# A change to a kernel

A Trainium2 kernel in raw Bass. Each change is traced through the code before it is run; then its result is given, and at the end why.

## The inputs

From the reference program:

~~~python
kernel_name = 'mk_cond_resid_d2_seqx_r4_969e3c'
~~~

The reference program's inputs, by name, type and shape:

~~~text
x: float32 [2, 1024, 256]
fside_Bx8_0: float32 [2, 8]
condB_sharedgateprob: float32 [2]
itok_B_0_2: int32 [2]
L0_cond_Wg: float32 [8, 256, 1024]
L0_cond_Wu: float32 [8, 256, 1024]
L0_cond_Wd: float32 [8, 1024, 256]
L0_cond_Sg: float32 [256, 1024]
L0_cond_Su: float32 [256, 1024]
L0_cond_Sd: float32 [1024, 256]
L1_cond_W1: float32 [256, 64]
L1_cond_b1: float32 [64]
L1_cond_v: float32 [64]
~~~

## The kernel

This version passes the check below. Parts that the changes do not touch are left out, as marked.

~~~python
from contextlib import ExitStack
from math import prod
import concourse.bass as bass
from concourse import mybir
F32 = mybir.dt.float32
F32R = mybir.dt.float32r
I32 = mybir.dt.int32
ALU = mybir.AluOpType
ACT = mybir.ActivationFunctionType
AX_X = mybir.AxisListType.X
P = 128
BANK = 512
# ... lines 13 to 16 left out
def cond_resid_kernel(nc, x, fside, shared_gate, prompt_type, Wg, Wu, Wd, Sg, Su, Sd, W1, b1, v, out):
    B, S, D = x.shape
    E, _, F = Wg.shape
    A = W1.shape[1]
    KD = D // P
    NT = S // BANK
    NJ = S // P
    NEXP = E + 1
    FT = F // P
    CHUNK = 4
# ... lines 27 to 30 left out
    HB = LAG + 1
    RING = 6
    RAWS = 2
# ... lines 34 to 40 stand in the diff
        for k, n in enumerate(numbers):
            turn_of.setdefault(n, k)
            groups.append((b, n, k == 0, k == len(numbers) - 1))
# ... lines 44 to 55 left out
    for n in range(3, NU):
        at = n - 3
        if n >= RING:
            at = max(first_group[n] - 7 + min(turn_of[n], CHUNK - 1), max(round_at) + 1, final_group[n - RING])
# ... lines 60 to 63 left out
    acc_of_b = [acc_before[end_of_b[b]] + 1 for b in range(B)]
    x_dram = x.rearrange("b (h j p) d -> b h p j d", p=P, j=PIECE)
    out_dram = out.rearrange("b (h j p) d -> b h p j d", p=P, j=PIECE)
    with ExitStack() as ctx:
        base = (nc.sbuf_base + 511) // 512 * 512
        cursor = [base]
        def place(name, shape, dt, offset):
            return nc.alloc_sbuf_tensor_at(name, shape, dt, offset=offset)
        def sb(name, shape, dt=F32):
            offset = cursor[0]
            cursor[0] += (prod(shape[1:]) * 4 + 31) // 32 * 32
            return place(name, shape, dt, offset)
        def bank(name):
            return ctx.enter_context(nc.psum_tensor(name, [P, BANK], F32))
        def sem(name):
            return ctx.enter_context(nc.semaphore(name))
        xT = sb("xT", [P, B, KD, S])
        l1_at = []
# ... lines 82 to 116 left out
        w_before = sb("w_before", [P, B])
        w_after = sb("w_after", [P, B])
        w_self = sb("w_self", [P, B])
# ... lines 120 to 128 stand in the diff
        ident = sb("ident", [P, P])
        before = sb("before", [P, P])
        after = sb("after", [P, P])
# ... lines 132 to 177 stand in the diff
        v_ps = [bank(f"v_ps{i}") for i in range(2)]
        x_loaded = [[sem(f"x_loaded{b}{i}") for i in range(NJ // PIECE)] for b in range(B)]
        gates_loaded = sem("gates_loaded")
        l1_loaded = sem("l1_loaded")
# ... lines 182 to 214 left out
        h_done = [sem(f"h_done{t}") for t in range(NT)]
        h_hi_done = [sem(f"h_hi_done{t}") for t in range(NT)]
        h_split = [sem(f"h_split{t}") for t in range(NT)]
        down_done = [sem(f"down_done{t}") for t in range(NT)]
        acc_read = [sem(f"acc_read{t}") for t in range(NT)]
        attn_done = sem("attn_done")
        tanh_done = sem("tanh_done")
# ... lines 222 to 225 left out
        col_ready = sem("col_ready")
        row_done = sem("row_done")
        row_copied = sem("row_copied")
        row_edges = sem("row_edges")
        blk_done = sem("blk_done")
        max_done = sem("max_done")
# ... lines 232 to 240 stand in the diff
        stored = sem("stored")
        DVE_L1 = {}
        def dve_steps(b, *names):
            for name in names:
                DVE_L1[name, b] = len(DVE_L1) + 1
        HEAD = 2
# ... lines 247 to 270 stand in the diff
        def x_source(b, q):
            if q in SQ:
                return s_tmp[SQ[q]][:]
            t, k = BLOCK[q]
            return xT[:, b, k, t * BANK:(t + 1) * BANK] if b else acc[k][t][:]
# ... lines 276 to 294 left out
        def _(sp):
# ... lines 296 to 298 left out
            for i in range(NJ // PIECE):
                sp.wait_ge(x_loaded[0][i], 16)
            load_gu(sp, 1)
            sp.dma_start(probs[:], fside.unsqueeze(0).broadcast_to([P, B, E])).then_inc(gates_loaded, 16)
            sp.dma_start(sg[:], shared_gate.unsqueeze(0).broadcast_to([P, B])).then_inc(gates_loaded, 16)
            load_d(sp, 0)
            for i in range(NJ // PIECE):
# ... lines 306 to 314 stand in the diff
                sp.wait_ge(d_split, (m - RAWS + 1) * PAIR)
                load_d(sp, m)
            for b in range(B):
                for i in range(NJ // PIECE):
                    sp.wait_ge(out_done, b * NJ + (i + 1) * PIECE)
                    sp.dma_start(out_dram[b, i], x_nat[:, b, i * PIECE:(i + 1) * PIECE, :]).then_inc(stored, 16)
            sp.wait_ge(stored, 16 * B * NJ // PIECE)
        @block.gpsimd
        def _(pool):
            steps = [0]
            t_steps = [0]
            def const(ins):
                steps[0] += 1
                ins.then_inc(const_step, 1)
                pool.wait_ge(const_step, steps[0])
# ... lines 330 to 334 left out
            nc.gpsimd.memset(ones[:], 1.0).then_inc(ones_ready, 1)
            pool.wait_ge(ones_ready, 2)
            nc.gpsimd.affine_select(out=ident[:], in_=ones[:], compare_op=ALU.is_equal, fill=0.0, base=0,
                                    pattern=[[1, P]], channel_multiplier=-1).then_inc(ident_ready, 1)
            def split(src, hi, lo, n, hi_done, hi_count, lo_done):
                nc.gpsimd.tensor_tensor(hi, src, zero[:, 0:1].unsqueeze(2).broadcast_to([P, n, P]),
                                        ALU.add).then_inc(hi_done, 1)
                pool.wait_ge(hi_done, hi_count)
                nc.gpsimd.tensor_tensor(lo, src, hi.bitcast(F32), ALU.subtract).then_inc(lo_done, 1)
# ... lines 344 to 350 left out
            def split_d(n):
# ... lines 352 to 356 left out
                nc.gpsimd.tensor_tensor(wd_hi[:, n % RING, :], raw_d[:, s, j, :], zero[:, 0:1].broadcast_to([P, D]),
                                        ALU.add).then_inc(d_hi_done, 1)
                pool.wait_ge(d_hi_done, n + 1)
                nc.gpsimd.tensor_tensor(wd_lo[:, n % RING, :], raw_d[:, s, j, :], wd_hi[:, n % RING, :].bitcast(F32),
                                        ALU.subtract).then_inc(d_split, 1)
            def combine_pair(m):
# ... lines 363 to 372 left out
                combine(s, slice(0, P))
                split(w[:, 3:8, :], hi[:, 2:NP, :], lo[:, 2:NP, :], NP - 2, gu_hi_done, 1, gu_split)
                combine(s, slice(P, PAIR * P))
            def constants():
# ... lines 377 to 393 stand in the diff
                const(nc.gpsimd.tensor_scalar(w_before[:], is_post[:], -1.0, 1.0, ALU.mult, ALU.add))
                const(nc.gpsimd.tensor_scalar(w_after[:], is_pre[:], -1.0, 1.0, ALU.mult, ALU.add))
                const(nc.gpsimd.tensor_tensor(w_self[:], is_pre[:], is_post[:], ALU.add))
                for flag, w in ((f_before, w_before), (f_after, w_after), (f_self, w_self)):
# ... lines 398 to 401 left out
            def masks(b):
                one = slice(b, b + 1)
                const(nc.gpsimd.tensor_scalar(cnt[:, b, :], pos[:], cnt_slope[:, one], cnt_rest[:, one],
                                              ALU.mult, ALU.add))
                const(nc.gpsimd.tensor_scalar(mask[:, b, :], ident[:], w_self[:, one], None, ALU.mult))
                for m, w in ((before, w_before), (after, w_after)):
# ... lines 408 to 415 stand in the diff
            def make_gates():
                pool.wait_ge(gates_loaded, 2 * 16)
                nc.gpsimd.tensor_scalar(sg_rest[:], sg[:], -1.0, 1.0, ALU.mult, ALU.add).then_inc(gate_step, 1)
                nc.gpsimd.tensor_copy(gates[:, :, E:NEXP], sg[:].unsqueeze(2)).then_inc(gate_step, 1)
                pool.wait_ge(gate_step, 2)
                nc.gpsimd.tensor_tensor(gates[:, :, 0:E], probs[:], sg_rest[:].unsqueeze(2).broadcast_to([P, B, E]),
                                        ALU.mult).then_inc(gate_step, 1)
# ... lines 423 to 431 left out
                split_d(n)
            assert steps[0] == CONST_STEPS
# ... lines 434 to 439 stand in the diff
            load_gu(act, 0)
            act.wait_ge(ones_ready, 2)
            nc.scalar.activation(warm[:], zero[:], ACT.Silu).then_inc(warm_done, 1)
            def copy_xT(b, *blocks):
                for t, k in blocks:
                    act.wait_ge(xT_done, (b * NT + t) * KD + k + 1)
                    nc.scalar.activation(xT[:, b, k, t * BANK:(t + 1) * BANK], acc[k][t][:],
                                         ACT.Copy).then_inc(xT_copied, 1)
            def round_x(b, q):
                if q in SQ:
                    act.wait_ge(s_done[b], SQ[q] + 1)
                elif b == 0:
                    act.wait_ge(xT_done, BLOCK[q][0] * KD + BLOCK[q][1] + 1)
                nc.scalar.activation(xs_hi[b][:, XQ[q], :], x_source(b, q), ACT.Copy).then_inc(xs_hi_done[b], 1)
            def round_w(n):
# ... lines 455 to 457 left out
                elif n >= RING // 2:
                    act.wait_ge(xT_done, B * KD * NT)
                s, j = n // PAIR % RAWS, n % PAIR
                part = slice(2 if n == 1 else 0, NP)
                nc.scalar.activation(weights(n)[0][:, part, :], raw[:, s, 1 + part.start:8, j * P:(j + 1) * P],
                                     ACT.Copy).then_inc(gu_hi_done, 1)
            def seed(i):
# ... lines 465 to 467 left out
                nc.scalar.activation(v_ps[i % 2][:], g_ps[:], ACT.Copy).then_inc(seeded, 1)
            def gate_first(i):
# ... lines 470 to 472 left out
                nc.scalar.activation(silu0[:, i % 2, :], g_ps[:], ACT.Silu).then_inc(silu0_done, 1)
            def keep_p7(i):
# ... lines 475 to 477 left out
                nc.scalar.activation(p7_sb[:], e_ps[:], ACT.Copy).then_inc(p7_copied, 1)
            def keep_v(i):
# ... lines 480 to 482 left out
                nc.scalar.activation(v_part[:], v_ps[i % 2][:], ACT.Copy).then_inc(v_copied, 1)
# ... lines 484 to 488 left out
            def round_h(t, i):
                act.wait_ge(h_done[t], i + 1)
# ... lines 491 to 511 stand in the diff
                    act.wait_ge(x1_done, b * NB + n + 1)
                    nc.scalar.activation(x1[b][:, n * JB:(n + 1) * JB, 0:D],
                                         X1[b][n][:].rearrange("p (j d) -> p j d", d=D),
                                         ACT.Copy).then_inc(x1_copied, 1)
            def exp_blocks(b):
                act.wait_ge(dve_l1, DVE_L1["earg", b])
# ... lines 518 to 524 stand in the diff
                    n, at = j * P // BANK, slice(j * P % BANK, j * P % BANK + P)
                    src = carry[b][:, j * P:(j + 1) * P]
                    if b == 0:
# ... lines 528 to 536 stand in the diff
                    act.wait_ge(dve_l1, DVE_L1[f"parg{j * P // BANK}", b])
                    nc.scalar.activation(probT[b][:, j, :], probT[b][:, j, :], ACT.Exp,
# ... lines 539 to 545 stand in the diff
                    copy_x1(0, 0)
                elif k == 4:
                    copy_x1(0, 3)
# ... lines 549 to 557 stand in the diff
            for q in (1, 2, 4):
                round_x(0, q)
# ... lines 560 to 563 left out
            nc.scalar.activation(weights(1)[0][:, 0:2, :], raw[:, 0, 1:3, P:PAIR * P], ACT.Copy).then_inc(gu1_hi_done, 1)
# ... lines 565 to 571 left out
            for i in range(NG):
# ... lines 573 to 590 left out
                    round_w(round_at[i])
                for q in ROUND_X1.get(i, ()):
# ... lines 593 to 601 stand in the diff
            copy_x1(1, 0, 1)
            exp_blocks(1)
            copy_x1(1, 2, 3)
# ... lines 605 to 612 stand in the diff
            def half_of(b, t, k):
                return xT[:, b, k, t * BANK:(t + 1) * BANK]
            def combine_x(b, q):
                a11, a12, a21, a22 = (half_of(b, t, k) for t in range(NT) for k in range(KD))
# ... lines 617 to 622 left out
                if q == 7:
                    ins = nc.vector.tensor_tensor(dst, a11, a21, ALU.subtract)
                elif q == 5:
                    ins = nc.vector.scalar_tensor_tensor(out=dst, in0=a21, scalar=-1.0, in1=a22,
                                                         op0=ALU.mult, op1=ALU.subtract)
                elif q == 6:
                    dve.wait_ge(s_done[b], SQ[5] + 1)
                    ins = nc.vector.scalar_tensor_tensor(out=dst, in0=s1n, scalar=-1.0,
                                                         in1=acc[0][0][:] if b == 0 else a11,
                                                         op0=ALU.mult, op1=ALU.subtract)
                else:
                    dve.wait_ge(s_done[b], SQ[6] + 1)
                    ins = nc.vector.tensor_tensor(dst, a12, s2, ALU.subtract)
                ins.then_inc(s_done[b], 1)
            def rest_x(b, q):
                dve.wait_ge(xs_hi_done[b], ROUNDED[b].index(q) + 1)
                if b == 0 and q in BLOCK:
                    dve.wait_ge(xT_copied, tuple(BLOCK).index(q) + 1)
# ... lines 641 to 684 left out
            def hidden_second(i):
# ... lines 686 to 689 left out
                nc.vector.scalar_tensor_tensor(out=h1[:], in0=silu1[:], scalar=gate_of(i), in1=up1[:],
                                               op0=ALU.mult, op1=ALU.mult).then_inc(h_done[1], 1)
            def hidden_first(i):
                dve.wait_ge(silu0_done, i + 1)
                dve.wait_ge(p_done[3], i + 1)
                nc.vector.scalar_tensor_tensor(out=v_ps[i % 2][:], in0=silu0[:, i % 2, :], scalar=gate_of(i),
                                               in1=v_ps[i % 2][:], op0=ALU.mult, op1=ALU.mult).then_inc(h_done[0], 1)
            def rest_h(t, i):
                dve.wait_ge(h_hi_done[t], i + 1)
                nc.vector.tensor_tensor(h_lo[t][:, i % HB, :], h_of(t, i), h_hi[t][:, i % HB, :].bitcast(F32),
                                        ALU.subtract).then_inc(h_split[t], 1)
            def add_acc(t, i):
                b = groups[i][0]
                half = slice(t * BANK, (t + 1) * BANK)
                dve.wait_ge(down_done[t], i + 1)
                for d in range(KD):
                    nc.vector.tensor_tensor(xT[:, b, d, half], acc[d][t][:], xT[:, b, d, half],
                                            ALU.add).then_inc(acc_read[t], 1)
            counted = [0]
            def step_done(name, b, ins):
                counted[0] += 1
                assert DVE_L1[name, b] == counted[0], (name, b)
                ins.then_inc(dve_l1, 1)
            def after_step(name, b):
                dve.wait_ge(dve_l1, DVE_L1[name, b])
            def block_maxima(b):
                nc.vector.memset(row_before[b][:, 0:1], NEG_INF).then_inc(row_edges, 1)
                nc.vector.memset(row_after[b][:, P - 1:P], NEG_INF).then_inc(row_edges, 1)
                dve.wait_ge(row_copied, 2 * (b + 1))
# ... lines 719 to 725 stand in the diff
                    row_after[b][:, P - 2::-1], row[b][:, P - 1:0:-1], row[b][:, P - 1:0:-1], NEG_INF,
                    ALU.max, ALU.max))
            def max_joins(b):
                step_done("bias", b, nc.vector.tensor_scalar(carry_bias[:, b, :], blk_mask[:, b, :],
                                                             blk_max[:, b:b + 1], None, ALU.add))
# ... lines 731 to 759 stand in the diff
                    dve.wait_ge(max_copied, n + 1)
                k = BANK // P
                step_done(f"parg{n}", b, nc.vector.tensor_tensor(
                    probT[b][:, n * k:(n + 1) * k, :], MAXB[b][n][:].rearrange("p (j q) -> p j q", q=P),
# ... lines 764 to 771 stand in the diff
                    dve.wait_ge(pool_done, b * NJ + j + 1)
                    step_done(f"den{j}", b, nc.vector.tensor_tensor(den[:, b, j:j + 1], ps[:, D:D + 1],
                                                                    cnt[:, b, j:j + 1], ALU.mult))
                    after_step(f"den{j}", b)
                    step_done(f"rden{j}", b, nc.vector.reciprocal(rden[:, b, j:j + 1], den[:, b, j:j + 1]))
                    after_step(f"rden{j}", b)
                    nc.vector.scalar_tensor_tensor(out=x_nat[:, b, j, :], in0=ps[:, 0:D],
                                                   scalar=rden[:, b, j:j + 1], in1=x1[b][:, j, 0:D],
                                                   op0=ALU.mult, op1=ALU.add).then_inc(out_done, 1)
            def second_layer(k):
                if k == 1:
                    dve.wait_ge(const_step, CONST_STEPS)
# ... lines 784 to 792 stand in the diff
                elif k in (5, 6):
                    prob_args(0, k - 5)
            for i in range(NG):
# ... lines 796 to 811 left out
                if i == 2:
                    dve.wait_ge(xT_copied, len(BLOCK) + KD * NT)
                for q in COMBINE_X1.get(i, ()):
                    combine_x(1, q)
                for q in REST_X1.get(i, ()):
                    rest_x(1, q)
# ... lines 818 to 832 stand in the diff
            def transpose_x(b, *halves):
                n = NJ // NT
                for t in halves:
                    for k in range(KD):
                        for j in range(n):
                            if k == 0 and j % PIECE == 0:
                                pe.wait_ge(x_loaded[b][(t * n + j) // PIECE], 16)
                            mm = nc.tensor.transpose(acc[k][t][:, j * P:(j + 1) * P],
                                                     x_nat[:, b, t * n + j, k * P:(k + 1) * P], ident[:])
                        mm.then_inc(xT_done, 1)
# ... lines 843 to 872 left out
            def p7(i):
# ... lines 874 to 877 left out
                if i - 1 in bank_users:
                    pe.wait_ge(*bank_users[i - 1][0])
# ... lines 880 to 891 left out
            def down(t, i):
# ... lines 893 to 895 left out
                if first and acc_before[i]:
                    pe.wait_ge(acc_read[t], KD * acc_before[i])
                elif first:
                    pe.wait_ge(xT_copied, len(BLOCK) + KD * NT)
                pe.wait_ge(h_split[t], i + 1)
                for d in range(KD):
                    cols = slice(d * P, (d + 1) * P)
# ... lines 903 to 919 stand in the diff
                nc.tensor.transpose(ROW[b], score_col[:, b, :], ident[:]).then_inc(row_done, 1)
            def spread_blocks(b):
                pe.wait_ge(dve_l1, DVE_L1["diag", b])
                nc.tensor.matmul(BLK[b], ones[0:NJ, :], blk_max_diag[:, b, :], start=True,
# ... lines 924 to 930 stand in the diff
                    if n >= 2:
                        pe.wait_ge(x1_copied, b * NB + n - 1)
                    for j in range(JB):
                        for k in range(KD):
                            tok = (n * JB + j) * P
                            mm = nc.tensor.transpose(X1[b][n][:, j * D + k * P:j * D + (k + 1) * P],
# ... lines 937 to 947 stand in the diff
            def pooled(b, blocks):
                for j in blocks:
                    n = b * NJ + j
# ... lines 951 to 964 stand in the diff
                          L1_AT + 4: ((x1_copied, 4), None),
                          L1_AT + 5: ((dve_l1, DVE_L1["parg0", 0]), None),
                          L1_AT + 6: ((dve_l1, DVE_L1["parg1", 0]), None)}
            def first_bank(k):
# ... lines 969 to 975 stand in the diff
                    transpose_x1(0, 0)
                elif k == 3:
                    spread_blocks(0)
                elif k == 4:
                    transpose_x1(0, 3)
# ... lines 981 to 991 stand in the diff
            pe.wait_ge(blank_ready, 1)
            keep_busy(12)
            pe.wait_ge(ident_ready, 1)
            transpose_x(0, *range(NT))
# ... lines 996 to 1000 left out
            for i in range(NG):
                if i == L1_AT:
                    pe.wait_ge(const_step, CONST_STEPS)
# ... lines 1004 to 1020 left out
                second_bank(i - L1_AT)
                if i >= LAG:
                    down(1, i - LAG)
            for t in range(NT):
# ... lines 1025 to 1032 stand in the diff
            block_sums(0, range(2, 3))
            score_rows(1)
            block_sums(0, range(3, 5))
# ... lines 1036 to 1038 left out
            pe.wait_ge(row_copied, 2 * B)
            spread_maxima(1, 0)
            pe.wait_ge(dve_l1, DVE_L1["earg", 1])
# ... lines 1042 to 1052 left out
def kernel(**inputs):
# ... lines 1054 to 1058 left out
    for name in _INS:
        a = np.ascontiguousarray(inputs[name])
        arrays[f"in_{name}"] = a
        args.append(nc.dram_tensor(f"in_{name}", a.shape, mybir.dt.from_np(a.dtype), kind="ExternalInput").ap())
    args.append(nc.dram_tensor("out_x", inputs["x"].shape, F32, kind="ExternalOutput").ap())
    cond_resid_kernel(nc, *args)
    return run_bass_kernel_spmd(nc, [arrays], core_ids=[0]).results[0]["out_x"]
~~~

## The check

Each version is built for the chip and then run in the instruction-level simulator with its race detector on. The run must end, and the outputs must be finite and agree with the reference within bounds. A version can fail by a data race, a semaphore race, a deadlock, NaN or inf, wrong values, a read of memory that it has not written, or a refusal by the build. The simulator fills memory that was never written with NaN and refuses most reads of bytes that still belong to an earlier tile.

## Change 1, to the kernel above

~~~diff
--- before.py
+++ after.py
@@ -34,7 +34,9 @@
     JB = BANK // D
     NB = NJ // JB
     PIECE = 2
-    XA = D + 1
+    XA = D + 2
+    LANES = (0, 32, 64)
+    LANE = 32
     tiles = [(e, f) for e in range(NEXP) for f in range(FT)]
     uses, groups, turn_of = [], [], {}
     def turn(b, numbers):
@@ -120,9 +122,10 @@
         f_before = sb("f_before", [P, B])
         f_after = sb("f_after", [P, B])
         f_self = sb("f_self", [P, B])
-        W1_sb = sb("W1_sb", [P, KD, A])
-        b1_sb = sb("b1_sb", [A, 1])
-        v_sb = sb("v_sb", [A, 1])
+        assert NT * A == P
+        W1_sb = sb("W1_sb", [P, KD, 3 * A])
+        b1_sb = sb("b1_sb", [P, 1])
+        v_sb = sb("v_sb", [P, NT])
         ones = sb("ones", [P, P])
         zero = sb("zero", [P, 1])
         warm = sb("warm", [P, 1])
@@ -132,46 +135,56 @@
         eye = sb("eye", [P, NJ, NJ])
         pos_i = sb("pos_i", [P, NJ], I32)
         pos = sb("pos", [P, NJ])
-        blk_before = sb("blk_before", [NJ, NJ])
-        blk_after = sb("blk_after", [NJ, NJ])
+        lane_i = sb("lane_i", [P, 1], I32)
+        lane = sb("lane", [P, 1])
+        lane_used = sb("lane_used", [P, 1])
+        to_i = sb("to_i", [P, NJ], I32)
+        to = sb("to", [P, NJ])
+        blk_before = sb("blk_before", [P, NJ])
+        blk_after = sb("blk_after", [P, NJ])
+        blk_same = sb("blk_same", [P, NJ])
         mask = sb("mask", [P, B, P])
         mask_part = sb("mask_part", [P, P])
-        blk_mask = sb("blk_mask", [NJ, B, NJ])
-        blk_part = sb("blk_part", [NJ, NJ])
+        blk_mask = sb("blk_mask", [P, B, NJ])
+        blk_part = sb("blk_part", [P, NJ])
         cnt_rest = sb("cnt_rest", [P, B])
         cnt_slope = sb("cnt_slope", [P, B])
         cnt = sb("cnt", [P, B, NJ])
-        score_col = sb("score_col", [P, B, NJ])
-        blk_max = sb("blk_max", [NJ, B])
+        score_col = sb("score_col", [P, B, P])
+        blk_max = sb("blk_max", [P, B])
         blk_max_diag = sb("blk_max_diag", [NJ, B, NJ])
-        blk_arg = sb("blk_arg", [NJ, B, NJ])
-        carry_max = sb("carry_max", [NJ, B])
-        carry_bias = sb("carry_bias", [NJ, B, NJ])
-        blk_mask_to = sb("blk_mask_to", [NJ, B, NJ])
-        neg_eye = sb("neg_eye", [NJ, NJ])
+        blk_arg = sb("blk_arg", [P, B, NJ])
+        carry_max = sb("carry_max", [P, B])
+        carry_bias = sb("carry_bias", [P, B, NJ])
+        blk_mask_to = sb("blk_mask_to", [P, B, NJ])
         e_blk = sb("e_blk", [P, B, NJ])
-        e_diag = sb("e_diag", [P, B, NJ, NJ])
-        blk_sum = sb("blk_sum", [NJ, B, D + 1])
+        blk_sum = sb("blk_sum", [P, B, XA], F32R)
         den = sb("den", [P, B, NJ])
         rden = sb("rden", [P, B, NJ])
         assert cursor[0] <= nc.sbuf_usable_end
-        attnT, carry, x1, probT, neg_max = [], [], [], [], []
-        row, row_self, row_before, row_after = [], [], [], []
+        attnT, carry, carry_r, x1, probT, neg_max, e_diag = [], [], [], [], [], [], []
+        row, row_self, row_before, row_after, neg, neg_r = [], [], [], [], [], []
         for b in range(B):
             at = l1_at[b]
             probT.append(place(f"probT{b}", [P, NJ, P], F32, at))
             at += S * 4
-            neg_max.append(place(f"neg_max{b}", [NJ, NJ, P], F32, at))
+            neg_max.append(place(f"neg_max{b}", [2 * LANE, NJ, P], F32R, at))
+            carry_r.append(place(f"carry_r{b}", [P, S], F32R, at))
             at += S * 4
-            attnT.append(place(f"attnT{b}", [A, S], F32, at))
+            e_diag.append(place(f"e_diag{b}", [P, NJ, P], F32, at))
             at += S * 4
-            carry.append(place(f"carry{b}", [NJ, S], F32, at))
+            attnT.append(place(f"attnT{b}", [P, BANK], F32, at))
+            at += BANK * 4
+            carry.append(place(f"carry{b}", [P, S], F32, at))
             at += S * 4
             for name, where in (("row", row), ("row_self", row_self), ("row_before", row_before),
-                                ("row_after", row_after)):
-                where.append(place(f"{name}{b}", [NJ, P], F32, at))
+                                ("row_after", row_after), ("neg", neg)):
+                where.append(place(f"{name}{b}", [P, P], F32, at))
                 at += P * 4
+            neg_r.append(place(f"neg_r{b}", [2 * LANE, P], F32R, at))
+            at += P * 4
             x1.append(place(f"x1_{b}", [P, NJ, XA], F32, at))
+            assert at + NJ * XA * 4 <= l1_at[b] + 5 * S * 4 + (NJ * XA * 4 + 511) // 512 * 512 + S * 4
         acc = [[bank(f"acc{d}{t}") for t in range(NT)] for d in range(KD)]
         g_ps = bank("g_ps")
         e_ps = bank("e_ps")
@@ -232,9 +245,13 @@
         max_copied = sem("max_copied")
         dve_l1 = sem("dve_l1")
         e_done = sem("e_done")
+        diag_zeroed = sem("diag_zeroed")
+        carry_exp = sem("carry_exp")
+        carry_rounded = sem("carry_rounded")
         carry_done = sem("carry_done")
         prob_done = sem("prob_done")
         sum_done = sem("sum_done")
+        sum_rounded = sem("sum_rounded")
         sum_copied = sem("sum_copied")
         pool_done = sem("pool_done")
         out_done = sem("out_done")
@@ -247,24 +264,24 @@
         BLOCKS = ("blkmax", "diag", "before", "after")
         JOINS = ("bias", "max1", "max2")
         CARRIED = ("carg", "earg", "cmax")
-        MAXIMA = ("neg0", "neg1")
-        dve_steps(0, *BLOCKS, *JOINS, *CARRIED, *MAXIMA, "parg0", "parg1", "ediag")
-        dve_steps(1, *BLOCKS, *JOINS, *CARRIED, *MAXIMA, "ediag", "parg0", "parg1")
+        EDIAG = tuple(f"ediag{at}" for at in LANES)
+        MAXIMA = ("neg", "negr", "negl", "neg0", "neg1")
+        dve_steps(0, *BLOCKS, *JOINS, *CARRIED, *MAXIMA, "parg0", "parg1", *EDIAG)
+        dve_steps(1, *BLOCKS, *JOINS, *CARRIED, *MAXIMA, *EDIAG, "parg0", "parg1")
         dve_steps(0, *(f"{n}{j}" for j in range(NJ) for n in ("den", "rden")))
         dve_steps(1, *(f"{n}{j}" for j in range(NJ) for n in ("den", "rden")))
         L1_AT = end_of_b[0] + LAG + 1
-        ATTN = [e_ps, g_ps]
         X1 = [[e_ps, g_ps, g_ps, e_ps], [g_ps, e_ps, g_ps, e_ps]]
         COL = e_ps[:, 0:NJ]
-        ROW = [ps[0:NJ, 0:P] for ps in (g_ps, acc[0][NT - 1])]
+        ROW = [ps[:, 0:P] for ps in (g_ps, acc[0][NT - 1])]
         BLK = [ps[:, 0:NJ] for ps in (e_ps, acc[1][NT - 1])]
         MAXB = [[e_ps, e_ps], [acc[d][NT - 1] for d in range(KD)]]
-        SUM = [ps[0:NJ, 0:D + 1] for ps in (v_ps[0], g_ps)]
+        SUM = [ps[:, 0:XA] for ps in (v_ps[0], g_ps)]
         POOLED = [v_ps[1], v_ps[0], *(acc[d][0] for d in range(KD))]
         def weights(n):
             hi, lo = (wq_hi, wq_lo) if n % RING < RING // 2 else (wq_hi2, wq_lo2)
             return hi[:, n % RING % (RING // 2)], lo[:, n % RING % (RING // 2)]
-        CONST_STEPS = 2 + 2 + 1 + 1 + 1 + 1 + 6 + 3 + 3 + B * (2 + 4 + 6 + 3)
+        CONST_STEPS = 2 * NT + 2 + 4 + 2 + 1 + 3 + 1 + 1 + 1 + 1 + 6 + 3 + 3 + B * (2 + 4 + 6 + 3)
         SQ = {7: 0, 5: 1, 6: 2, 3: 3}
         BLOCK = {1: (0, 0), 2: (0, 1), 4: (1, 1)}
         ROUNDED = ((1, 2, 4, 7, 6, 5, 3), (1, 2, 7, 6, 4, 5, 3))
@@ -306,9 +323,10 @@
                 load_x(sp, 1, i)
             load_d(sp, 1)
             sp.dma_start(ptype_i[:], prompt_type.unsqueeze(0).broadcast_to([P, B])).then_inc(l1_loaded, 16)
-            sp.dma_start(W1_sb[:], W1.rearrange("(k p) a -> p k a", p=P)).then_inc(l1_loaded, 16)
-            sp.dma_start(b1_sb[:], b1.unsqueeze(1)).then_inc(l1_loaded, 16)
-            sp.dma_start(v_sb[:], v.unsqueeze(1)).then_inc(l1_loaded, 16)
+            sp.dma_start(W1_sb[:, :, A:2 * A], W1.rearrange("(k p) a -> p k a", p=P)).then_inc(l1_loaded, 16)
+            for t in range(NT):
+                sp.dma_start(b1_sb[t * A:(t + 1) * A, :], b1.unsqueeze(1)).then_inc(l1_loaded, 16)
+                sp.dma_start(v_sb[t * A:(t + 1) * A, t:t + 1], v.unsqueeze(1)).then_inc(l1_loaded, 16)
             for m in range(RAWS, NU // PAIR):
                 sp.wait_ge(gu_split, (m - RAWS + 1) * PAIR)
                 load_gu(sp, m)
@@ -377,17 +395,26 @@
                 for m, sign in ((before, 1), (after, -1)):
                     const(nc.gpsimd.affine_select(out=m[:], in_=ones[:], compare_op=ALU.is_gt, fill=0.0, base=0,
                                                   pattern=[[sign, P]], channel_multiplier=-sign))
-                for m, sign in ((blk_before, 1), (blk_after, -1)):
-                    const(nc.gpsimd.affine_select(out=m[:], in_=ones[0:NJ, 0:NJ], compare_op=ALU.is_gt, fill=0.0,
-                                                  base=0, pattern=[[sign, NJ]], channel_multiplier=-sign))
+                const(nc.gpsimd.iota(lane_i[:], pattern=[[0, 1]], base=0, channel_multiplier=1))
+                const(nc.gpsimd.iota(to_i[:], pattern=[[1, NJ]], base=0, channel_multiplier=0))
+                const(nc.gpsimd.tensor_copy(lane[:], lane_i[:]))
+                const(nc.gpsimd.tensor_copy(to[:], to_i[:]))
+                for at in LANES[1:]:
+                    const(nc.gpsimd.tensor_scalar(lane[at:at + LANE, :], lane[at:at + LANE, :], -float(at), None, ALU.add))
+                const(nc.gpsimd.tensor_scalar(lane_used[:], lane[:], float(NJ), None, ALU.is_lt))
+                for m, compare in ((blk_before, ALU.is_gt), (blk_after, ALU.is_lt), (blk_same, ALU.is_equal)):
+                    const(nc.gpsimd.tensor_scalar(m[:], to[:], lane[:, 0:1], lane_used[:, 0:1], compare, ALU.mult))
                 const(nc.gpsimd.affine_select(out=eye[:], in_=ones[:, 0:NJ * NJ].rearrange("p (i j) -> p i j", j=NJ),
                                               compare_op=ALU.is_equal, fill=0.0, base=0,
                                               pattern=[[1, NJ], [-1, NJ]], channel_multiplier=0))
-                const(nc.gpsimd.tensor_scalar(neg_eye[:], ident[0:NJ, 0:NJ], -1.0, None, ALU.mult))
+                const(nc.gpsimd.memset(score_col[:], 0.0))
+                for side in range(NT):
+                    const(nc.gpsimd.memset(W1_sb[:, :, 2 * side * A:(2 * side + 1) * A], 0.0))
+                    const(nc.gpsimd.memset(v_sb[(1 - side) * A:(2 - side) * A, side:side + 1], 0.0))
                 const(nc.gpsimd.iota(pos_i[:], pattern=[[P, NJ]], base=0, channel_multiplier=1))
                 const(nc.gpsimd.tensor_copy(pos[:], pos_i[:]))
             def flags():
-                pool.wait_ge(l1_loaded, 4 * 16)
+                pool.wait_ge(l1_loaded, (2 + 2 * NT) * 16)
                 const(nc.gpsimd.tensor_copy(ptype[:], ptype_i[:]))
                 const(nc.gpsimd.tensor_scalar(is_pre[:], ptype[:], 0.0, None, ALU.is_equal))
                 const(nc.gpsimd.tensor_scalar(is_post[:], ptype[:], 1.0, None, ALU.is_equal))
@@ -408,8 +435,8 @@
                     const(nc.gpsimd.tensor_scalar(mask_part[:], m[:], w[:, one], None, ALU.mult))
                     const(nc.gpsimd.tensor_tensor(mask[:, b, :], mask[:, b, :], mask_part[:], ALU.add))
                 for m, one_way, other_way in ((blk_mask, blk_before, blk_after), (blk_mask_to, blk_after, blk_before)):
-                    const(nc.gpsimd.tensor_scalar(m[:, b, :], one_way[:], w_before[0:NJ, one], None, ALU.mult))
-                    const(nc.gpsimd.tensor_scalar(blk_part[:], other_way[:], w_after[0:NJ, one], None, ALU.mult))
+                    const(nc.gpsimd.tensor_scalar(m[:, b, :], one_way[:], w_before[:, one], None, ALU.mult))
+                    const(nc.gpsimd.tensor_scalar(blk_part[:], other_way[:], w_after[:, one], None, ALU.mult))
                     const(nc.gpsimd.tensor_tensor(m[:, b, :], m[:, b, :], blk_part[:], ALU.add))
                 for m in (mask[:, b, :], blk_mask[:, b, :], blk_mask_to[:, b, :]):
                     const(nc.gpsimd.tensor_scalar(m, m, 1.0, -NEG_INF, ALU.subtract, ALU.mult))
@@ -434,6 +461,7 @@
             for b in range(B):
                 pool.wait_ge(p_done[3], end_of_b[b] + 1)
                 nc.gpsimd.memset(x1[b][:, :, D:XA], 1.0).then_inc(x1_ones, 1)
+                nc.gpsimd.memset(e_diag[b][:], 0.0).then_inc(diag_zeroed, 1)
         @block.scalar
         def _(act):
             load_x(act, 0, 1)
@@ -491,21 +519,22 @@
                 if i >= HB:
                     act.wait_ge(down_done[t], i - HB + 1)
                 nc.scalar.activation(h_hi[t][:, i % HB, :], h_of(t, i), ACT.Copy).then_inc(h_hi_done[t], 1)
-            def tanh(b, t):
-                act.wait_ge(attn_done, b * NT + t + 1)
-                nc.scalar.activation(attnT[b][:, t * BANK:(t + 1) * BANK], ATTN[t][0:A, :], ACT.Tanh,
-                                     bias=b1_sb[:, 0:1]).then_inc(tanh_done, 1)
+            def tanh(b):
+                act.wait_ge(attn_done, b + 1)
+                nc.scalar.activation(attnT[b][:], e_ps[:], ACT.Tanh, bias=b1_sb[:, 0:1]).then_inc(tanh_done, 1)
             def copy_col(b):
                 act.wait_ge(col_done, b + 1)
-                nc.scalar.activation(score_col[:, b, :], COL, ACT.Copy).then_inc(col_ready, 1)
+                n = len(LANES)
+                nc.scalar.activation(score_col[:, b, 0:n * LANE].rearrange("p (n j) -> p n j", j=LANE)[:, :, 0:NJ],
+                                     COL.unsqueeze(1).broadcast_to([P, n, NJ]), ACT.Copy).then_inc(col_ready, 1)
             def copy_row(b):
                 act.wait_ge(row_done, b + 1)
                 nc.scalar.activation(row[b][:], ROW[b], ACT.Copy).then_inc(row_copied, 1)
                 nc.scalar.activation(row_self[b][:], ROW[b], ACT.Identity,
-                                     bias=f_self[0:NJ, b:b + 1]).then_inc(row_copied, 1)
+                                     bias=f_self[:, b:b + 1]).then_inc(row_copied, 1)
             def copy_max(n):
                 act.wait_ge(max_done, n + 1)
-                nc.scalar.activation(carry[0][:, n * BANK:(n + 1) * BANK], MAXB[0][n][0:NJ, :],
+                nc.scalar.activation(carry[0][:, n * BANK:(n + 1) * BANK], MAXB[0][n][:],
                                      ACT.Copy).then_inc(max_copied, 1)
             def copy_x1(b, *banks):
                 for n in banks:
@@ -518,7 +547,7 @@
                 nc.scalar.activation(e_blk[:, b, :], e_blk[:, b, :], ACT.Exp).then_inc(e_done, 1)
             def copy_sum(b):
                 act.wait_ge(sum_done, b + 1)
-                nc.scalar.activation(blk_sum[:, b, :], SUM[b], ACT.Copy).then_inc(sum_copied, 1)
+                nc.scalar.activation(blk_sum[:, b, :], SUM[b], ACT.Copy).then_inc(sum_rounded, 1)
             def exp_carry(b, blocks):
                 act.wait_ge(dve_l1, DVE_L1["bias", b])
                 for j in blocks:
@@ -528,9 +557,14 @@
                         act.wait_ge(max_copied, n + 1)
                     else:
                         act.wait_ge(dve_l1, DVE_L1[f"parg{n}", b])
-                        src = MAXB[b][n][0:NJ, at]
+                        src = MAXB[b][n][:, at]
                     nc.scalar.activation(carry[b][:, j * P:(j + 1) * P], src, ACT.Exp,
-                                         bias=carry_bias[:, b, j:j + 1]).then_inc(carry_done, 1)
+                                         bias=carry_bias[:, b, j:j + 1]).then_inc(carry_exp, 1)
+            def round_carry(b, n):
+                half = slice(n * BANK, (n + 1) * BANK)
+                act.wait_ge(carry_exp, b * NJ + (n + 1) * BANK // P)
+                act.wait_ge(max_done, (b + 1) * NT)
+                nc.scalar.activation(carry_r[b][:, half], carry[b][:, half], ACT.Copy).then_inc(carry_rounded, 1)
             def exp_probs(b, blocks):
                 act.wait_ge(col_ready, b + 1)
                 for j in blocks:
@@ -539,7 +573,7 @@
                                          bias=score_col[:, b, j:j + 1]).then_inc(prob_done, 1)
             def first_bank(k):
                 if k == 0:
-                    tanh(0, 0)
+                    tanh(0)
                 elif k == 1:
                     copy_col(0)
                 elif k == 2:
@@ -549,9 +583,7 @@
                 elif k in (5, 6):
                     copy_max(k - 5)
             def second_bank(k):
-                if k == 0:
-                    tanh(0, 1)
-                elif k == 1:
+                if k == 1:
                     copy_row(0)
                 elif k in (2, 3):
                     copy_x1(0, k - 1)
@@ -593,9 +625,10 @@
                     round_x(1, q)
             exp_blocks(0)
             exp_carry(0, range(NJ))
+            for n in range(NT):
+                round_carry(0, n)
             exp_probs(0, range(NJ))
-            for t in range(NT):
-                tanh(1, t)
+            tanh(1)
             copy_col(1)
             copy_row(1)
             copy_sum(0)
@@ -605,8 +638,10 @@
             for n in range(NT):
                 blocks = range(n * BANK // P, (n + 1) * BANK // P)
                 exp_probs(1, blocks)
+                if n:
+                    copy_sum(1)
                 exp_carry(1, blocks)
-            copy_sum(1)
+                round_carry(1, n)
         @block.vector
         def _(dve):
             nc.vector.memset(blank[:].bitcast(F32), 0.0).then_inc(blank_ready, 1)
@@ -719,7 +754,7 @@
                 step_done("blkmax", b, nc.vector.tensor_reduce(blk_max[:, b:b + 1], row[b][:], AX_X, ALU.max))
                 after_step("blkmax", b)
                 step_done("diag", b, nc.vector.tensor_scalar(blk_max_diag[:, b, :], ident[0:NJ, 0:NJ],
-                                                             blk_max[:, b:b + 1], None, ALU.mult))
+                                                             blk_max[0:NJ, b:b + 1], None, ALU.mult))
                 step_done("before", b, nc.vector.tensor_tensor_scan(
                     row_before[b][:, 1:P], row[b][:, 0:P - 1], row[b][:, 0:P - 1], NEG_INF, ALU.max, ALU.max))
                 step_done("after", b, nc.vector.tensor_tensor_scan(
@@ -731,29 +766,38 @@
                 after_step("after", b)
                 dve.wait_ge(row_edges, 2 * (b + 1))
                 step_done("max1", b, nc.vector.scalar_tensor_tensor(
-                    out=row_self[b][:], in0=row_before[b][:], scalar=f_before[0:NJ, b:b + 1],
+                    out=row_self[b][:], in0=row_before[b][:], scalar=f_before[:, b:b + 1],
                     in1=row_self[b][:], op0=ALU.add, op1=ALU.max))
                 after_step("max1", b)
                 step_done("max2", b, nc.vector.scalar_tensor_tensor(
-                    out=row_after[b][:], in0=row_after[b][:], scalar=f_after[0:NJ, b:b + 1],
+                    out=row_after[b][:], in0=row_after[b][:], scalar=f_after[:, b:b + 1],
                     in1=row_self[b][:], op0=ALU.add, op1=ALU.max))
             def carried_maxima(b):
                 dve.wait_ge(blk_done, b + 1)
-                step_done("carg", b, nc.vector.tensor_tensor(blk_arg[:, b, :], BLK[b][0:NJ, :], blk_mask_to[:, b, :],
+                step_done("carg", b, nc.vector.tensor_tensor(blk_arg[:, b, :], BLK[b], blk_mask_to[:, b, :],
                                                              ALU.add))
-                step_done("earg", b, nc.vector.tensor_tensor(e_blk[:, b, :], score_col[:, b, :], BLK[b],
+                step_done("earg", b, nc.vector.tensor_tensor(e_blk[:, b, :], score_col[:, b, 0:NJ], BLK[b],
                                                              ALU.subtract))
                 after_step("carg", b)
                 step_done("cmax", b, nc.vector.tensor_reduce(carry_max[:, b:b + 1], blk_arg[:, b, :], AX_X, ALU.max))
-            def negative_maxima(b, n):
+            def negative_maxima(b):
+                rows, rest = slice(0, 2 * LANE), slice(LANE, 2 * LANE)
                 after_step("max2", b)
                 after_step("cmax", b)
-                k = BANK // P
-                step_done(f"neg{n}", b, nc.vector.scalar_tensor_tensor(
-                    out=neg_max[b][:, n * k:(n + 1) * k, :], in0=row_after[b][:].unsqueeze(1).broadcast_to([NJ, k, P]),
-                    scalar=carry_max[:, b:b + 1],
-                    in1=neg_eye[:, n * k:(n + 1) * k].unsqueeze(2).broadcast_to([NJ, k, P]),
-                    op0=ALU.max, op1=ALU.mult))
+                step_done("neg", b, nc.vector.tensor_scalar(neg[b][rows, :], row_after[b][rows, :],
+                                                            carry_max[rows, b:b + 1], -1.0, ALU.max, ALU.mult))
+                after_step("neg", b)
+                step_done("negr", b, nc.vector.tensor_copy(neg_r[b][:], neg[b][rows, :]))
+                after_step("negr", b)
+                step_done("negl", b, nc.vector.tensor_tensor(neg_r[b][rest, :], neg[b][rest, :],
+                                                             neg_r[b][rest, :].bitcast(F32), ALU.subtract))
+            def spread_out(b, n):
+                after_step("negl", b)
+                k, rows = BANK // P, 2 * LANE
+                step_done(f"neg{n}", b, nc.vector.tensor_tensor(
+                    neg_max[b][:, n * k:(n + 1) * k, :],
+                    neg_r[b][:].bitcast(F32).unsqueeze(1).broadcast_to([rows, k, P]),
+                    blk_same[0:rows, n * k:(n + 1) * k].unsqueeze(2).broadcast_to([rows, k, P]), ALU.mult))
             def prob_args(b, n):
                 dve.wait_ge(max_done, b * NT + n + 1)
                 if b == 0:
@@ -764,8 +808,21 @@
                     mask[:, b, :].unsqueeze(1).broadcast_to([P, k, P]), ALU.add))
             def block_weights(b):
                 dve.wait_ge(e_done, b + 1)
-                step_done("ediag", b, nc.vector.tensor_tensor(
-                    e_diag[:, b], e_blk[:, b, :].unsqueeze(2).broadcast_to([P, NJ, NJ]), eye[:], ALU.mult))
+                dve.wait_ge(diag_zeroed, b + 1)
+                for at in LANES:
+                    step_done(f"ediag{at}", b, nc.vector.tensor_tensor(
+                        e_diag[b][:, :, at:at + NJ], e_blk[:, b, :].unsqueeze(2).broadcast_to([P, NJ, NJ]), eye[:],
+                        ALU.mult))
+            def rest_carry(b, n):
+                half, rows = slice(n * BANK, (n + 1) * BANK), slice(LANES[2], LANES[2] + LANE)
+                dve.wait_ge(carry_rounded, b * NT + n + 1)
+                nc.vector.tensor_tensor(carry_r[b][rows, half], carry[b][rows, half],
+                                        carry_r[b][rows, half].bitcast(F32), ALU.subtract).then_inc(carry_done, 1)
+            def rest_sum(b):
+                rows = slice(LANES[1], LANES[1] + LANE)
+                dve.wait_ge(sum_rounded, b + 1)
+                nc.vector.tensor_tensor(blk_sum[rows, b, :], SUM[b][rows, :], blk_sum[rows, b, :].bitcast(F32),
+                                        ALU.subtract).then_inc(sum_copied, 1)
             def finish(b, blocks):
                 for j in blocks:
                     ps = POOLED[j % len(POOLED)]
@@ -784,9 +841,11 @@
                     block_maxima(0)
                 elif k == 2:
                     max_joins(0)
+                elif k == 3:
+                    negative_maxima(0)
                 elif k == 4:
                     for n in range(NT):
-                        negative_maxima(0, n)
+                        spread_out(0, n)
             def second_layer_bank(k):
                 if k == 3:
                     carried_maxima(0)
@@ -818,15 +877,25 @@
             block_weights(0)
             add_acc(0, NG - 1)
             add_acc(1, NG - 1)
+            for n in range(NT):
+                rest_carry(0, n)
             block_maxima(1)
             max_joins(1)
             carried_maxima(1)
+            negative_maxima(1)
             for n in range(NT):
-                negative_maxima(1, n)
+                spread_out(1, n)
+            rest_sum(0)
             block_weights(1)
             for n in range(NT):
                 prob_args(1, n)
-            finish(0, range(NJ))
+            half = len(POOLED)
+            finish(0, range(half))
+            rest_carry(1, 0)
+            finish(0, range(half, half + HEAD))
+            rest_sum(1)
+            rest_carry(1, 1)
+            finish(0, range(half + HEAD, NJ))
             finish(1, range(NJ))
         @block.tensor
         def _(pe):
@@ -903,17 +972,19 @@
                     mm = three_pass(acc[d][t][:], wd_hi[:, n % RING, cols], wd_lo[:, n % RING, cols],
                                     h_hi[t][:, i % HB, :], h_lo[t][:, i % HB, :], first, end)
                 mm.then_inc(down_done[t], 1)
-            def attn(b, t):
-                pe.wait_ge(acc_read[t], KD * acc_of_b[b])
-                for k in range(KD):
-                    mm = nc.tensor.matmul(ATTN[t][0:A, :], W1_sb[:, k, :],
-                                          xT[:, b, k, t * BANK:(t + 1) * BANK], start=k == 0, stop=k == KD - 1)
+            def attn(b):
+                for t in range(NT):
+                    pe.wait_ge(acc_read[t], KD * acc_of_b[b])
+                    for k in range(KD):
+                        mm = nc.tensor.matmul(e_ps[:], W1_sb[:, k, (1 - t) * A:(1 - t) * A + P],
+                                              xT[:, b, k, t * BANK:(t + 1) * BANK], start=t == 0 and k == 0,
+                                              stop=t == NT - 1 and k == KD - 1, skip_group_check=True)
                 mm.then_inc(attn_done, 1)
             def score_cols(b):
-                pe.wait_ge(tanh_done, (b + 1) * NT)
-                for j in range(NJ):
-                    mm = nc.tensor.matmul(COL[:, j:j + 1], attnT[b][:, j * P:(j + 1) * P], v_sb[:, 0:1],
-                                          start=True, stop=True)
+                pe.wait_ge(tanh_done, b + 1)
+                n = NJ // NT
+                for j in range(n):
+                    mm = nc.tensor.matmul(COL[:, j::n], attnT[b][:, j * P:(j + 1) * P], v_sb[:], start=True, stop=True)
                 mm.then_inc(col_done, 1)
             def score_rows(b):
                 pe.wait_ge(col_ready, b + 1)
@@ -924,7 +995,8 @@
                                  stop=True).then_inc(blk_done, 1)
             def spread_maxima(b, n):
                 pe.wait_ge(dve_l1, DVE_L1[f"neg{n}", b])
-                nc.tensor.matmul(MAXB[b][n][:], ones[0:NJ, :], neg_max[b][:, n * BANK // P:(n + 1) * BANK // P, :],
+                nc.tensor.matmul(MAXB[b][n][:], ones[0:2 * LANE, :].bitcast(F32R),
+                                 neg_max[b][:, n * BANK // P:(n + 1) * BANK // P, :],
                                  start=True, stop=True).then_inc(max_done, 1)
             def transpose_x1(b, *banks):
                 for n in banks:
@@ -937,11 +1009,11 @@
                                                      xT[:, b, k, tok:tok + P], ident[:])
                     mm.then_inc(x1_done, 1)
             def block_sums(b, blocks):
-                pe.wait_ge(dve_l1, DVE_L1["ediag", b])
+                pe.wait_ge(dve_l1, DVE_L1[EDIAG[-1], b])
                 pe.wait_ge(x1_copied, NB * (b + 1))
                 pe.wait_ge(x1_ones, b + 1)
                 for j in blocks:
-                    mm = nc.tensor.matmul(SUM[b], e_diag[:, b, j, :], x1[b][:, j, 0:D + 1],
+                    mm = nc.tensor.matmul(SUM[b], e_diag[b][:, j, :], x1[b][:, j, 0:XA],
                                           start=j == 0, stop=j == NJ - 1, skip_group_check=True)
                 if NJ - 1 in blocks:
                     mm.then_inc(sum_done, 1)
@@ -951,14 +1023,14 @@
                     if n >= len(POOLED):
                         pe.wait_ge(out_done, n - len(POOLED) + 1)
                     pe.wait_ge(prob_done, n + 1)
-                    nc.tensor.matmul(POOLED[j % len(POOLED)][:, 0:D + 1], probT[b][:, j, :], x1[b][:, j, 0:D + 1],
-                                     start=True, stop=False)
+                    nc.tensor.matmul(POOLED[j % len(POOLED)][:, 0:XA], probT[b][:, j, :], x1[b][:, j, 0:XA],
+                                     start=True, stop=False, skip_group_check=True)
                 pe.wait_ge(sum_copied, b + 1)
                 for j in blocks:
-                    pe.wait_ge(carry_done, b * NJ + j + 1)
-                    nc.tensor.matmul(POOLED[j % len(POOLED)][:, 0:D + 1], carry[b][:, j * P:(j + 1) * P],
-                                     blk_sum[:, b, :], start=False, stop=True).then_inc(pool_done, 1)
-            bank_users = {L1_AT: ((tanh_done, 1), (tanh_done, 2)),
+                    pe.wait_ge(carry_done, b * NT + j * P // BANK + 1)
+                    nc.tensor.matmul(POOLED[j % len(POOLED)][:, 0:XA], carry_r[b][:, j * P:(j + 1) * P],
+                                     blk_sum[:, b, :], start=False, stop=True, skip_group_check=True).then_inc(pool_done, 1)
+            bank_users = {L1_AT: ((tanh_done, 1), None),
                           L1_AT + 1: ((col_ready, 1), (row_copied, 2)),
                           L1_AT + 2: ((x1_copied, 1), (x1_copied, 2)),
                           L1_AT + 3: ((dve_l1, DVE_L1["earg", 0]), (x1_copied, 3)),
@@ -969,7 +1041,7 @@
                 if k in range(7):
                     pe.wait_ge(gate1_done, L1_AT + k + 1)
                 if k == 0:
-                    attn(0, 0)
+                    attn(0)
                 elif k == 1:
                     score_cols(0)
                 elif k == 2:
@@ -981,11 +1053,9 @@
                 elif k in (5, 6):
                     spread_maxima(0, k - 5)
             def second_bank(k):
-                if k in range(4):
+                if k in range(1, 4):
                     pe.wait_ge(silu0_done, L1_AT + k + 2)
-                if k == 0:
-                    attn(0, 1)
-                elif k == 1:
+                if k == 1:
                     score_rows(0)
                 elif k in (2, 3):
                     transpose_x1(0, k - 1)
@@ -1025,8 +1095,7 @@
                 down(t, NG - LAG)
             for t in range(NT):
                 down(t, NG - 1)
-            attn(1, 0)
-            attn(1, 1)
+            attn(1)
             pe.wait_ge(h_split[0], NG)
             block_sums(0, range(2))
             score_cols(1)
~~~

### Trace

1. Inventory in diff order.
   - Constants: `XA` becomes D+2; `LANES`/`LANE` are new.
   - SBUF: `W1_sb`, `b1_sb`, `v_sb`, `score_col` and the `blk_*` tiles widen; `lane`, `to`, `blk_same`, `lane_used` are new; `neg_eye` goes.
   - Overlay at `l1_at[b]`: `carry_r` shares bytes with `neg_max`; `e_diag`, `neg`, `neg_r` are added.
   - Semaphores: `diag_zeroed`, `carry_exp`, `carry_rounded`, `sum_rounded` are added; `carry_done` and `sum_copied` move to Vector.
   - Step names, `CONST_STEPS`, and the ROW/BLK/SUM views change.
   - Loads: b1 and v are loaded NT times.
   - GpSimd: lane constants, zero fills, `e_diag` memset.
   - Scalar: one `tanh`, `copy_col` into three lanes, `round_carry`, an earlier `copy_sum(1)`.
   - Vector: `negative_maxima` is split, and `spread_out`, `rest_carry`, `rest_sum` are added.
   - Tensor: one `attn` in `e_ps`, paired `score_cols`, F32R matmuls, wider `pooled`.

2. Does `CONST_STEPS` still agree? KD=2, D=256, NT=2, A=64, S=1024, NJ=8 fit the layout. `constants()` counts 2 triangles, 4 iota/copies, 2 lane shifts, 1 `lane_used`, 3 block masks, `eye`, the `score_col` memset, 2·NT zero fills, `pos_i` and `pos`. The formula's new head lists the same items, and the 6+3+3 and per-batch terms are unchanged. The count closes.

3. Are the new constants right? Lane rows 32..63 and 64..95 become 0..31; rows 96..127 keep 96 and up, so `lane_used` is 0 there. `is_gt` gives to>lane, as the old `affine_select` gave j-p>0. W1 occupies A:2A, with zeros at 0:A and 2A:3A. v fills (rows 0:64, col 0) and (64:128, col 1), with memsets on the opposite quarters. `l1_loaded` receives 1+1+2·2=6 loads, and the wait is `(2 + 2 * NT) * 16` = 96. Every byte has a writer.

4. Is the packed attention correct? At t=0 the slice A:A+P is [W1|0], and at t=1 the slice 0:P is [0|W1]. Both accumulate in `e_ps`, with `start` only on the first of four matmuls. `score_cols` writes `COL[:, j::4]`: j=0 gives blocks 0 and 4, j=3 gives 3 and 7. Each is a complete sum, so a later `start` that clears bits leaves finished data alone, as the Trainium skill's PSUM page states. `tanh_done` now reaches b+1, and the waits use b+1 and 1.

5. Do unused lanes produce NaN? `score_col` is zeroed before Tensor's `CONST_STEPS` wait, and `copy_col` follows that through `col_done`. The transposed rows outside lanes are therefore 0. Their block masks become NEG_INF, so `carry` exponentiates to 0 and `blk_same` zeroes their `neg_max`. `e_diag` outside 0..7, 32..39, 64..71 stays 0 from the memset, which Vector awaits. These rows are finite.

6. Does the three-lane product work? `carry_r` holds hi, hi, lo; `blk_sum` holds hi, lo, hi. The sum is hi·hi + hi·lo + lo·hi. The maxima use hi in rows 0..31 and lo in 32..63. Widths 258, 128 and 512 are even. `ones.bitcast(F32R)` holds 1.0; whether the builder objects to such a view the Trainium skill does not say, but `blank` is likewise written through an F32 view.

7. Can `carry_r` overwrite `neg_max` too early? `round_carry` waits `max_done` ≥ 2 for b=0 and ≥ 4 for b=1, after both maxima matmuls. The carry counts are 4, 8, 12, 16, and `pooled` asks `carry_done` 1,1,1,1,2 and so on, then 3 and 4. Closed.

8. Overlay size: x1 begins at 3·4096+2048+4096+6·512=21504 and ends at 29760. The assert allows 20480+8704+4096=33280. The `e_diag` memset uses the `p_done[3]` gate that already guarded `x1`; the lines defining earlier use of those bytes are left out.

9. Can Vector's step order break? `negative_maxima(0)` sits in `second_layer(3)`, while its input `cmax` comes from `second_layer_bank(3)`. The call sites are left out, so no failure is shown. In the tail, rows maxima, `spread_out(1)` and then `rest_sum(0)` match the step numbering.

10. Who reads `SUM[0]` now? `SUM` begins with `v_ps[0]`, and `POOLED` is `[v_ps[1], v_ps[0], ...]`, so block j=1 of `pooled(0)` overwrites the same bank. Formerly Scalar's `copy_sum(0)` was the only reader. It precedes `copy_x1(1, 0, 1)` on Scalar's queue, and `transpose_x1(1, 2)` waits `x1_copied` ≥ 5, so Tensor passed behind that read if those transposes came first. Scalar is strict FIFO.

11. Does anything do the same for the new reader? `rest_sum(0)` reads `SUM[b][rows, :]` on Vector after `sum_rounded` 1, following `spread_out(1)`. In `pooled`, the first loop at j=1 waits only `prob_done` ≥ 2, then issues a `start=True` matmul into `v_ps[0]`. `pe.wait_ge(sum_copied, b + 1)` comes after that loop. `prob_done` for b=0 is raised by Scalar long before `rest_sum(0)`.

12. Could another Tensor wait cover it? `spread_maxima(1, 1)` awaits `neg1`, one Vector instruction ahead of `rest_sum(0)`, so it does not cover the read. `block_sums(1)` awaits the last `EDIAG` of b=1, which follows `rest_sum(0)`; placed before `pooled(0)` it would close the gap. Its position is in lines left out. Vector's new order puts `rest_sum(1)` after six blocks of `finish(0)`, which fits a `block_sums(1)` after pooling starts, but does not prove it. On the printed waits the matmul write and the Vector read of `v_ps[0]` are unordered, and the PSUM page calls that bank and quadrant overlap a collision.

13. Deadlock check of the tail: `rest_sum(0)` needs `block_sums(0)`, started before the b=1 maxima. `finish(0, range(4))` frees four banks, so blocks 4..7 can proceed before `rest_sum(1)`. No printed cycle appears.

14. Weighing: arithmetic, counts and overlay close. The open place is the added Vector read of `v_ps[0]`, with the only dedicated wait placed after the overwriting matmul. The forecast is a data race, tempered by the hidden position of `block_sums(1)`.

Verdict before the run: it fails with a data race (chance of passing: 45 in 100).

### Result

The version failed with a data race.

~~~text
PsumBankConflict: PSUM bank conflict (core 0): PE WRITE(v_ps0) and the earlier DVE READ(v_ps0) both use PSUM bank 6, partitions 32-63, and nothing orders them: the earlier instruction is DVE instruction #1130 and engine PE is only synchronized with DVE instructions through #1129.
Prior Instruction I-7698 : DVE TensorTensor wait:S[sum_rounded]>=1 out=[dt.float32r@blk_sum_128_set+16512:[[516, 32], [1, 258]]] in=[dt.float32@v_ps0_set+16384:[[512, 32], [1, 258]], dt.float32@blk_sum_128_set+16512:[[516, 32], [1, 258]]] op=AluOpType.subtract  update:S[sum_copied]++1
Current Instruction I-14211 :  PE Matmult wait:S[prob_done]>=2 out=[dt.float32@v_ps0_set:[[512, 128], [1, 258]]] in=[dt.float32@x1_0_143_set+258:[[2064, 128], [1, 258]], dt.float32@probT0_131_set+128:[[1024, 128], [1, 128]]] start_tensor_calc=True stop_tensor_calc=False tile_size=(128, 128) tile_position=(0, 0) 
~~~

## Trying a fix

Step 11 found it: DVE #1130 is `rest_sum(0)` reading `v_ps0`, partitions 32-63; the Matmult waiting `prob_done` 2 is block 1 of `pooled(0)`. #1129 is step 12's `neg1`. `sum_copied` must be awaited before the first loop, whose matmuls raise no semaphore.

~~~diff
--- before.py
+++ after.py
@@ -1019,4 +1019,5 @@
                     mm.then_inc(sum_done, 1)
             def pooled(b, blocks):
+                pe.wait_ge(sum_copied, b + 1)
                 for j in blocks:
                     n = b * NJ + j
@@ -1026,5 +1027,4 @@
                     nc.tensor.matmul(POOLED[j % len(POOLED)][:, 0:XA], probT[b][:, j, :], x1[b][:, j, 0:XA],
                                      start=True, stop=False, skip_group_check=True)
-                pe.wait_ge(sum_copied, b + 1)
                 for j in blocks:
                     pe.wait_ge(carry_done, b * NT + j * P // BANK + 1)
~~~

The wait for `sum_copied` now precedes every pooled matmul, so `v_ps[0]` is overwritten only after `rest_sum(0)` completes. The count is unchanged. No new cycle follows: the first-loop matmuls signal nobody, so `rest_sum` never needed them, and the same wait already stood before the second loop. `SUM[1]` is `g_ps`, which pooling does not write. The remaining risk is a second fault in the later tail or in the rounded three-lane values, not reached by the first run. Chance of passing: 86 in 100.

The patched version passed the check.

The pass confirms that waiting for `sum_copied` before the first loop cures the race; the patched version was not run on a chip. It orders more than needed: block 0 of `pooled(0)` writes `v_ps[1]`, and `pooled(1)` never writes `g_ps`, yet both wait. "`rest_sum` never needed them" is too broad: `rest_sum(1)` follows `finish(0, ...)`, which needs earlier `pooled(0)` matmuls. Those await only count 1.

## Why change 1 failed

The deciding rule, from the Trainium skill's PSUM page, is that two engines must not use one bank and quadrant unordered. Before the change the only reader of `SUM[0]` was Scalar's `copy_sum(0)`, and Tensor likely passed behind it through `x1_copied`. The page reports wrong data from colliding reads, with error 1004; an early matmul would also overwrite the sums. Whether timing makes them meet on a chip was not run.

The trace in hindsight. The forecast was right, and by the real cause. Steps 10 to 12 decided it.

Step 1 is wrong that the `BLK` view changes and that all the `blk_*` tiles widen: the definitions of `BLK` and `blk_max_diag` stand unchanged in the diff. Neither bears on the race.

Step 12 left open the place of `block_sums(1)`. The message settles that no wait orders the pair. Steps 8, 9 and 10 also leaned on left-out lines: the earlier use of the overlay, the call sites of `second_layer`, and the tail order on Tensor. The patched version settles the first two doubts only for the simulator; the third concerns the kernel before the change, which also passed.

To carry over. When a change adds a later reader of a PSUM bank on another engine than its next writer, check that the writer is ordered behind that read, by the read's own semaphore or by another wait that covers it. The wait must come before the first write to the bank and quadrant, not after a loop that already writes there.
